# A change to a kernel

A Trainium2 kernel in Tile for eight cores. Each change is traced through the code before it is run; then its result is given, and at the end why.

## The inputs

From the reference program:

~~~python
kernel_name = 'mk_adj_resnorm_d2_adj_r2_9cea06'
~~~

The reference program's inputs, by name, type and shape, before any split over the cores:

~~~text
x: bfloat16 [4096, 128]
adj: bfloat16 [4096, 4096]
L0_gnn_W1: bfloat16 [128, 128]
L0_gnn_b1: bfloat16 [128]
L0_gnn_W2: bfloat16 [128, 128]
L0_gnn_b2: bfloat16 [128]
L1_gnn_W1: bfloat16 [128, 128]
L1_gnn_b1: bfloat16 [128]
L1_gnn_W2: bfloat16 [128, 128]
L1_gnn_b2: bfloat16 [128]
~~~

## The kernel

This version passes the check below.

~~~python
from concourse import mybir, bass
F32 = mybir.dt.float32
BF = mybir.dt.bfloat16
F16 = mybir.dt.float16
I32 = mybir.dt.int32
U32 = mybir.dt.uint32
ACTF = mybir.ActivationFunctionType
ALU = mybir.AluOpType
AX = mybir.AxisListType
BETA = 2.0 ** -10
def input_shard_spec():
    s = (("core_a", "core_b", "hbm"), None)
    return {"x": s, "adj": s}
def kernel(tc, ins, outs):
    nc = tc.nc
    out = outs[0]
    te, ve, se, ge = nc.tensor, nc.vector, nc.scalar, nc.gpsimd
    with tc.sbuf_pool(name="sb", bufs=1) as sb, tc.psum_pool(name="ps", bufs=1) as pp, tc.tile_pool(
        name="dr", bufs=1, space=bass.MemoryType.DRAM
    ) as dr:
        A = sb.tile([128, 3, 4096], BF, name="A")
        AT = sb.tile([128, 8, 4, 512], BF, name="AT")
        xs = sb.tile([128, 4, 128], BF, name="xs")
        wts = {k: sb.tile([128, 128], BF, name=k) for k in ("L0_gnn_W1", "L0_gnn_W2", "L1_gnn_W1", "L1_gnn_W2")}
        Y1 = sb.tile([128, 4, 8, 128], F16, name="Y1")
        Z = sb.tile([128, 4, 8, 128], F16, name="Z")
        R = sb.tile([128, 8, 4, 128], BF, name="R")
        Y2 = sb.tile([128, 4, 8, 129], BF, name="Y2")
        X1 = sb.tile([128, 4, 8, 128], BF, name="X1")
        H2 = sb.tile([128, 4, 8, 128], BF, name="H2")
        FIN = sb.tile([128, 8, 4, 128], BF, name="FIN")
        T = dr.tile([4096, 128], BF, name="T")
        K = [sb.tile([128, 4, 1024], F32, name="K%d" % i) for i in range(2)]
        with tc.collective(
            replica_groups=[list(range(8))],
            shared_outs=[Y1[:], Z[:], R[:], Y2[:], X1[:], H2[:], FIN[:], T[:]],
            sems=29,
        ) as cc, tc.manual_schedule():
            sems = list(cc.sems)
            def bcast(dst, src, pat, acq=None):
                s = sems.pop(0)
                inc = cc.remote_dma_broadcast_einops(dst, src, remote_sem=s, repeat=pat)
                cc.wait_inc(s, inc, acquire=[dst if acq is None else acq])
            def big(dt=F32, n=1024):
                return pp.tile([128, n], dt, name="big", tag="big", bufs=2)
            def misc(dt=F32, n=512):
                return pp.tile([128, n], dt, name="misc", tag="misc", bufs=2)
            def acc():
                return pp.tile([128, 512], F32, name="acc", tag="acc", bufs=2)
            xv = ins["x"][:, :].rearrange("(p t) f -> p t f", p=128)
            av = ins["adj"][:, :].rearrange("(p t) j -> p t j", p=128)
            se.preload_act_table_set("natural_log_exp_and_others")
            se.dma_start(out=xs[:], in_=xv)
            brow = {k: sb.tile([1, 128], BF, name=k + "r") for k in ("L0_gnn_b1", "L0_gnn_b2", "L1_gnn_b2")}
            b1c0 = sb.tile([128, 1], BF, name="b1c0")
            for k in ("L0_gnn_W1", "L0_gnn_W2"):
                se.dma_start(out=wts[k][:], in_=ins[k][:, :])
            for k in brow:
                se.dma_start(out=brow[k][:], in_=ins[k][:].unsqueeze(0))
            pieces = [(t, h * 2048, 2048) for t in range(3) for h in range(2)] + [(3, q * 1024, 1024) for q in range(4)]
            def At(t, c0):
                if t == 3:
                    return A[:, 0 if c0 < 2048 else 1, (c0 % 2048):(c0 % 2048) + 1024]
                return A[:, t, c0:c0 + 2048]
            for t, c0, n in pieces[:6]:
                nc.sync.dma_start(out=At(t, c0), in_=av[:, t, c0:c0 + n])
            def load_last():
                for t, c0, n in pieces[6:]:
                    nc.sync.dma_start(out=At(t, c0), in_=av[:, t, c0:c0 + n])
                nc.sync.dma_start(out=b1c0[:], in_=ins["L1_gnn_b1"][:].unsqueeze(1))
                for k in ("L1_gnn_W1", "L1_gnn_W2"):
                    nc.sync.dma_start(out=wts[k][:], in_=ins[k][:, :])
            zero = sb.tile([128, 512], BF, name="zero")
            ve.memset(zero[:], 0.0)
            onesb = sb.tile([128, 128], BF, name="onesb")
            ve.memset(onesb[:], 1.0)
            def warm(n):
                junkp = misc()
                for _ in range(n):
                    te.matmul(junkp[:], lhsT=zero[:, 0:128], rhs=zero[:], start=True, stop=True)
            warm(9)
            dif = sb.tile([128, 128], I32, name="dif")
            ge.iota(dif[:], pattern=[[1, 128]], base=0, channel_multiplier=-1)
            idb = sb.tile([128, 128], BF, name="idb")
            ve.tensor_scalar(idb[:], dif[:], 0.0, None, ALU.is_equal)
            idh = sb.tile([128, 128], F16, name="idh")
            ve.tensor_copy(out=idh[:], in_=idb[:])
            negb = sb.tile([128, 128], BF, name="negb")
            ve.memset(negb[:], -1.0)
            ve.memset(R[:], 0.0)
            eps5 = sb.tile([128, 1], F32, name="eps5")
            ve.memset(eps5[:], 1e-5)
            ion = sb.tile([128, 128], I32, name="ion")
            ge.iota(ion[:], pattern=[[1, 128]], base=0, channel_multiplier=0)
            ionb = sb.tile([128, 128], BF, name="ionb")
            ioh = sb.tile([128, 32], I32, name="ioh")
            ge.iota(ioh[:], pattern=[[1, 4], [512, 8]], base=0, channel_multiplier=0)
            iohf = sb.tile([128, 32], F32, name="iohf")
            for i in range(2):
                ge.iota(K[i][:].rearrange("p a b -> p (a b)").bitcast(U32), pattern=[[1, 4], [512, 8], [4, 128]], base=0,
                        channel_multiplier=0)
            xT = sb.tile([128, 512], BF, name="xT")
            xw1 = sb.tile([128, 4, 128], F32, name="xw1")
            xw2 = sb.tile([128, 4, 129], BF, name="xw2")
            xb = sb.tile([128, 4, 128], F32, name="xb")
            b1bc = sb.tile([128, 128], F32, name="b1bc")
            b1c = sb.tile([128, 1], F32, name="b1c")
            b2k = sb.tile([128, 128], BF, name="b2k")
            def xside1():
                m = misc(BF, 1024)
                for t in range(4):
                    te.transpose(m[:, t * 128:(t + 1) * 128], xs[:, t, :], idb[:])
                ve.tensor_copy(out=xT[:], in_=m[:, 0:512])
            def xside2():
                m = misc()
                for t in range(4):
                    te.matmul(m[:, t * 128:(t + 1) * 128], lhsT=xT[:, t * 128:(t + 1) * 128], rhs=wts["L0_gnn_W1"][:],
                              start=(t == 0), stop=(t == 3), skip_group_check=True)
                ve.tensor_copy(out=xw1[:].rearrange("p t f -> p (t f)"), in_=m[:])
            def xside2b():
                m = misc()
                for t in range(4):
                    te.matmul(m[:, t * 128:(t + 1) * 128], lhsT=xT[:, t * 128:(t + 1) * 128], rhs=wts["L0_gnn_W2"][:],
                              start=(t == 0), stop=(t == 3), skip_group_check=True)
                ve.tensor_copy(out=xw2[:, :, 0:128], in_=m[:].rearrange("p (t f) -> p t f", t=4))
                ve.memset(xw2[:, :, 128], 1.0)
            def xside3():
                m = misc()
                for i, k in enumerate(("L0_gnn_b1", "L0_gnn_b2", "L1_gnn_b2")):
                    te.matmul(m[:, i * 128:(i + 1) * 128], lhsT=onesb[0:1, :], rhs=brow[k][:], start=(i == 0),
                              stop=(i == 2), skip_group_check=True)
                ve.tensor_copy(out=b1bc[:], in_=m[:, 0:128])
                for t in range(4):
                    ve.tensor_tensor(xb[:, t, :], m[:, 128:256], xs[:, t, :], ALU.add)
                ve.tensor_scalar(b2k[:], m[:, 256:384], 1.0 / 128, None, ALU.mult)
                ve.tensor_copy(out=ionb[:], in_=ion[:])
                ve.tensor_copy(out=iohf[:], in_=ioh[:])
            deg = sb.tile([128, 4], F32, name="deg")
            degp = sb.tile([128, 3, 2], F32, name="degp")
            ld = sb.tile([128, 4], F32, name="ld")
            d = sb.tile([128, 4], F32, name="d")
            y1 = sb.tile([128, 4, 128], F16, name="y1")
            def piece(t, c0, n):
                ptt = big(BF, 2048)
                for q in range(n // 128):
                    a, tj = q // 4, q % 4
                    te.transpose(ptt[:, q * 128:(q + 1) * 128], At(t, c0)[:, a * 512 + tj:a * 512 + 512:4], idb[:])
                def evac(eng, a, m):
                    o = AT[:, c0 // 512 + a:c0 // 512 + a + m, :, t * 128:(t + 1) * 128]
                    i = ptt[:, a * 512:(a + m) * 512].rearrange("p (a b c) -> p a b c", a=m, b=4)
                    if eng is se:
                        se.activation(out=o, in_=i, func=ACTF.Copy)
                    else:
                        ve.tensor_copy(out=o, in_=i)
                if t == 3 and c0 == 3072:
                    evac(ve, 0, 1)
                    evac(se, 1, 1)
                else:
                    for a in range(0, n // 512, 2):
                        evac(ve, a, 2)
            def accum(t, c0, n):
                junk = sb.tile([128, 2048], BF, name="junk", tag="junk", bufs=1)
                se.activation(out=junk[:], in_=At(t, c0), func=ACTF.Copy,
                              accum_out=degp[:, t, c0 // 2048:c0 // 2048 + 1])
            def degree(t):
                if t < 3:
                    se.activation(out=ld[:, t:t + 1], in_=degp[:, t, 0:1], func=ACTF.Ln, bias=degp[:, t, 1:2])
                else:
                    pd = misc()
                    for r in range(8):
                        for tj in range(4):
                            te.matmul(pd[:, 0:1], lhsT=AT[:, r, tj, t * 128:(t + 1) * 128], rhs=onesb[:, 0:1],
                                      start=(r == 0 and tj == 0), stop=(r == 7 and tj == 3))
                    se.activation(out=ld[:, t:t + 1], in_=pd[:, 0:1], func=ACTF.Ln)
                se.activation(out=d[:, t:t + 1], in_=ld[:, t:t + 1], func=ACTF.Exp, scale=-0.5)
                se.activation(out=y1[:, t, :], in_=xw1[:, t, :], func=ACTF.Copy, scale=d[:, t:t + 1])
                bcast(Y1[:, t, :, :], y1[:, t, :], "R p f -> S p R f")
                if t < 3:
                    ge.tensor_tensor(deg[:, t:t + 1], degp[:, t, 0:1], degp[:, t, 1:2], ALU.add)
                else:
                    ve.tensor_copy(out=deg[:, t:t + 1], in_=pd[:, 0:1])
            a1 = [acc(), acc()]
            def reg(a, t):
                return a[t % 2][:, (t // 2) * 128:(t // 2 + 1) * 128]
            def lap(a, Y, t, tj, start=False, stop=False):
                for r in range(8):
                    te.matmul(a(t), lhsT=AT[:, r, tj, t * 128:(t + 1) * 128],
                              rhs=Y[:, tj, r, 0:128], start=start and r == 0, stop=stop and r == 7,
                              skip_group_check=True)
            def lap1(t, tj):
                lap(lambda t: reg(a1, t), Y1, t, tj, start=(tj == 0 and t < 2), stop=(tj == 3))
            accum(*pieces[0])
            accum(*pieces[1])
            piece(*pieces[0])
            xside1()
            xside2()
            piece(*pieces[1])
            degree(0)
            accum(*pieces[2])
            accum(*pieces[3])
            piece(*pieces[2])
            xside2b()
            piece(*pieces[3])
            load_last()
            degree(1)
            accum(*pieces[4])
            accum(*pieces[5])
            xside3()
            piece(*pieces[4])
            piece(*pieces[5])
            degree(2)
            lap1(0, 0)
            lap1(1, 0)
            for i in range(6, 10):
                piece(*pieces[i])
            lap1(2, 0)
            degree(3)
            bcast(T[:, :].rearrange("(r p t) f -> r p t f", r=8, t=4), xw2[:, :, 0:128], "R p t f -> S R p t f", T[:, :])
            ve.tensor_copy(out=b1c[:], in_=b1c0[:])
            lap1(3, 0)
            for tj in range(1, 3):
                for t in range(4):
                    lap1(t, tj)
            zv = sb.tile([128, 4, 128], F32, name="zv")
            zn = sb.tile([128, 4, 128], F16, name="zn")
            zT = sb.tile([128, 4, 128], F16, name="zT")
            z2 = sb.tile([128, 4, 128], F16, name="z2")
            sq = sb.tile([128, 4], F32, name="sq")
            hm = sb.tile([128, 4, 3], BF, name="hm")
            r1 = sb.tile([128, 4], F32, name="r1")
            rT = sb.tile([3, 4, 128], BF, name="rT")
            cs = sb.tile([128, 4], F32, name="cs")
            al = sb.tile([128, 4], F32, name="al")
            nb = sb.tile([128, 4], F32, name="nb")
            ncs = sb.tile([128, 4], F32, name="ncs")
            def z_v(t):
                c = slice(t, t + 1)
                ve.scalar_tensor_tensor(zv[:, t, :], reg(a1, t), d[:, c], b1bc[:], ALU.mult, ALU.add)
            def z_n(t):
                ve.scalar_tensor_tensor(zn[:, t, :], zv[:, t, :], 0.1, zv[:, t, :], ALU.mult, ALU.max)
                junk = sb.tile([128, 128], F32, name="zsq", tag="zsq", bufs=2)
                se.activation(out=junk[:], in_=zn[:, t, :], func=ACTF.Square, accum_out=sq[:, t:t + 1])
            def z_t(t):
                zp[t] = misc(F16, 1024)
                te.transpose(zp[t][:, 0:128], zn[:, t, :], idh[:])
            def z_s(t):
                ve.tensor_copy(out=zT[:, t, :], in_=zp[t][:, 0:128])
                se.activation(out=z2[:, t, :], in_=zp[t][:, 0:128], func=ACTF.Copy, scale=2.0)
                bcast(Z[:, t, :, :], zT[:, t, :], "R p c -> S p R c")
            def sq_split(a, b):
                c = slice(a, b)
                ve.tensor_copy(out=hm[:, c, 0], in_=sq[:, c])
                ve.tensor_tensor(r1[:, c], sq[:, c], hm[:, c, 0], ALU.subtract)
                ve.tensor_copy(out=hm[:, c, 1], in_=r1[:, c])
                ve.tensor_tensor(hm[:, c, 2], r1[:, c], hm[:, c, 1], ALU.subtract)
            def sq_send(a, b):
                pr = misc(BF, 1024)
                for t in range(a, b):
                    te.transpose(pr[0:3, t * 128:(t + 1) * 128], hm[:, t, :], idb[:])
                ve.tensor_copy(out=rT[:, a:b, :].rearrange("p a b -> p (a b)"), in_=pr[0:3, a * 128:b * 128])
                bcast(R[0:3, :, a:b, :], rT[:, a:b, :], "R p t c -> S p R t c")
            def key_scale(a, b):
                c = slice(a, b)
                ve.tensor_scalar(cs[:, c], sq[:, c], mu[:], 1e-18, ALU.add, ALU.add)
                ve.reciprocal(al[:, c], cs[:, c])
                ge.tensor_scalar(ncs[:, c], cs[:, c], -1.0, None, ALU.mult)
                ve.scalar_tensor_tensor(nb[:, c], al[:, c], -1.0, sq[:, c], ALU.mult, ALU.mult)
                ve.tensor_scalar(nb[:, c], nb[:, c], -BETA, None, ALU.add)
            zp = {}
            mu = sb.tile([128, 1], F32, name="mu")
            mj = sb.tile([128, 4], F32, name="mj")
            lap1(0, 3)
            z_v(0)
            lap1(1, 3)
            z_n(0)
            z_v(1)
            z_n(1)
            lap1(2, 3)
            z_t(0)
            z_s(0)
            z_v(2)
            z_n(2)
            lap1(3, 3)
            z_t(1)
            z_s(1)
            z_v(3)
            z_t(2)
            z_n(3)
            z_s(2)
            z_t(3)
            sq_split(0, 3)
            z_s(3)
            sq_send(0, 3)
            pm = misc()
            te.matmul(pm[:, 0:3], lhsT=onesb[:], rhs=hm[:, 0:3, 0], start=True, stop=True)
            se.activation(out=mj[:, 0:3], in_=pm[:, 0:3], func=ACTF.Copy, accum_out=mu[:], scale=1.0 / (384 * 16))
            key_scale(0, 3)
            sq_split(3, 4)
            key_scale(3, 4)
            xg = A[:, 0, 0:2048].rearrange("p (a b c) -> p a b c", a=4, b=4)
            oh = A[:, 0, 2048:4096].rearrange("p (a b c) -> p a b c", a=4, b=4)
            eh = sb.tile([128, 16, 32], BF, name="eh")
            d2 = sb.tile([128, 4], F32, name="d2")
            S = sb.tile([128, 4, 4], F32, name="S")
            y2 = sb.tile([128, 4, 129], BF, name="y2")
            vv, v8 = {}, {}
            lab = sb.tile([128, 16], U32, name="lab")
            lp = sb.tile([128, 16], U32, name="lp")
            lh = sb.tile([128, 16], U32, name="lh")
            lpf = sb.tile([128, 16], F32, name="lpf")
            lhf = sb.tile([128, 16], F32, name="lhf")
            s1 = sb.tile([128, 4, 4], F32, name="s1")
            ls = sb.tile([128, 4, 4], F32, name="ls")
            sr = sb.tile([128, 4, 4], F32, name="sr")
            ss = sb.tile([128, 4], F32, name="ss")
            l2 = sb.tile([128, 4], F32, name="l2")
            noh = A[:, 2, 0:2048].rearrange("p (a b) -> p a b", a=16)
            def gram(t, tj):
                k16 = K[t % 2][:].rearrange("p a b -> p (a b)").bitcast(F16)
                g = big()
                for e in range(2):
                    te.matmul(g[:, e * 512:(e + 1) * 512], lhsT=z2[:, t, :],
                              rhs=Z[:, tj, 4 * e:4 * e + 4, :].rearrange("p a b -> p (a b)"), start=True, stop=False)
                for e in range(2):
                    te.matmul(g[:, e * 512:(e + 1) * 512], lhsT=negb[:], rhs=R[:, 4 * e:4 * e + 4, tj, :], start=False,
                              stop=True)
                se.activation(out=k16[:, tj * 2048 + 1:(tj + 1) * 2048:2], in_=g[:], func=ACTF.Identity,
                              bias=nb[:, t:t + 1], scale=al[:, t:t + 1])
                if tj == 0:
                    vv[t] = sb.tile([128, 4, 8], F32, name="vv", tag="vv", bufs=2)
                ve.max(out=vv[t][:, tj, :], in_=K[t % 2][:, tj, :])
                if tj == 3:
                    v8[t] = sb.tile([128, 8], F32, name="v8", tag="v8", bufs=2)
                    ve.max(out=v8[t][:], in_=vv[t][:].rearrange("p a b -> p (a b)"))
            def post_v8(t):
                c = slice(t, t + 1)
                ve.tensor_scalar(s1[:, t, :], v8[t][:].bitcast(F16)[:, 1:8:2], BETA, ncs[:, c], ALU.add, ALU.mult)
                ve.tensor_scalar(lab[:, 4 * t:4 * t + 4], v8[t][:].bitcast(U32)[:, 0:4], 0xFFF, None, ALU.bitwise_and)
                ve.tensor_scalar(s1[:, t, :], s1[:, t, :], 0.0, 1e-10, ALU.max, ALU.add)
            def gather(t, ks=range(4)):
                for k in ks:
                    ge.indirect_dma_start(out=xg[:, t, k, :], out_offset=None, in_=T[:, :],
                                          in_offset=bass.IndirectOffsetOnAxis(ap=lab[:, 4 * t + k:4 * t + k + 1], axis=0))
            def pa(t, i):
                c = slice(t, t + 1)
                if i == 0:
                    se.activation(out=ls[:, t, :], in_=s1[:, t, :], func=ACTF.Ln)
                elif i == 1:
                    se.activation(out=sr[:, t, :], in_=ls[:, t, :], func=ACTF.Exp, scale=0.5)
                elif i == 2:
                    se.activation(out=S[:, t, :], in_=sr[:, t, :], func=ACTF.Exp, scale=-0.5, accum_out=ss[:, c])
                elif i == 3:
                    se.activation(out=l2[:, c], in_=ss[:, c], func=ACTF.Ln, bias=deg[:, c])
                elif i == 4:
                    se.activation(out=d2[:, c], in_=l2[:, c], func=ACTF.Exp, scale=-0.5)
            def send_y2(t, eng):
                if eng is se:
                    se.activation(out=y2[:, t, :], in_=xw2[:, t, :], func=ACTF.Copy, scale=d2[:, t:t + 1])
                else:
                    eng.tensor_scalar(y2[:, t, :], xw2[:, t, :], d2[:, t:t + 1], None, ALU.mult)
                bcast(Y2[:, t, :, :], y2[:, t, :], "R p f -> S p R f")
            a2 = [acc(), acc()]
            todo2 = [(tj, t, r) for tj in range(3) for t in range(4) for r in range(8)]
            def lap2(n):
                for tj, t, r in todo2[:n]:
                    te.matmul(reg(a2, t), lhsT=AT[:, r, tj, t * 128:(t + 1) * 128], rhs=Y2[:, tj, r, 0:128],
                              start=(tj == 0 and r == 0 and t < 2), stop=False, skip_group_check=True)
                del todo2[:n]
            for t in range(4):
                for c in range(4):
                    gram(t, c)
                    if t == 0 and c == 0:
                        sq_send(3, 4)
                    if t and c == 0:
                        post_v8(t - 1)
                    if t > 1 and c == 0:
                        pa(t - 2, 3)
                        pa(t - 2, 4)
                        send_y2(t - 2, ge)
                    if t and c:
                        pa(t - 1, c - 1)
                    if t and c == 1:
                        gather(t - 1, range(3 if t == 3 else 4))
                    if (t, c) >= (2, 3):
                        lap2(5)
            pa(2, 3)
            pa(2, 4)
            send_y2(2, se)
            gather(2, range(3, 4))
            post_v8(3)
            for i in range(5):
                pa(3, i)
            gather(3, range(1))
            send_y2(3, se)
            gather(3, range(1, 4))
            lap2(64 - 25)
            ve.tensor_scalar(lp[:], lab[:], 2, 127, ALU.logical_shift_right, ALU.bitwise_and)
            ve.tensor_scalar(lh[:], lab[:], 0xE03, None, ALU.bitwise_and)
            ve.tensor_copy(out=lpf[:], in_=lp[:])
            ve.tensor_copy(out=lhf[:], in_=lh[:])
            def one_hot(t, eng):
                for q in range(4 * t, 4 * t + 4):
                    ve.tensor_scalar(noh[:, q, :], ionb[:], lpf[:, q:q + 1], None, ALU.is_equal)
                m = misc(BF, 1024)
                for k in range(4):
                    te.transpose(m[:, k * 128:(k + 1) * 128], noh[:, 4 * t + k, :], idb[:])
                o = oh[:, t, :, :].rearrange("p k i -> p (k i)")
                if eng is se:
                    se.activation(out=o, in_=m[:, 0:512], func=ACTF.Copy)
                else:
                    ve.tensor_copy(out=o, in_=m[:, 0:512])
            one_hot(0, se)
            one_hot(1, se)
            lap2(16)
            one_hot(2, se)
            one_hot(3, se)
            lap2(16)
            ve.tensor_tensor(eh[:], iohf[:].unsqueeze(1).broadcast_to([128, 16, 32]),
                             lhf[:].unsqueeze(2).broadcast_to([128, 16, 32]), ALU.is_equal)
            ve.tensor_tensor(eh[:], eh[:], S[:].rearrange("p t k -> p (t k)").unsqueeze(2).broadcast_to([128, 16, 32]),
                             ALU.mult)
            wm = sb.tile([128, 16, 32], BF, name="wm")
            w = sb.tile([128, 16], F32, name="w")
            ml = misc()
            for q in range(16):
                te.matmul(ml[:, q * 32:(q + 1) * 32], lhsT=oh[:, q // 4, q % 4, :], rhs=Y2[:, :, :, 128],
                          start=(q == 0), stop=(q == 15), skip_group_check=True)
            dws = A[:, 1, 0:2048].rearrange("p (a b) -> p a b", a=16)
            def w_m(hh):
                hs = slice(hh * 8, hh * 8 + 8)
                ve.tensor_tensor(wm[:, hs, :], ml[:, hh * 256:(hh + 1) * 256].rearrange("p (a b) -> p a b", a=8),
                                 eh[:, hs, :], ALU.mult)
            def w_r(hh):
                hs = slice(hh * 8, hh * 8 + 8)
                ve.tensor_reduce(w[:, hs], wm[:, hs, :], AX.X, ALU.add)
            def w_d(t):
                for q in range(4 * t, 4 * t + 4):
                    if q in (2, 3, 6, 7, 11, 15):
                        se.activation(out=dws[:, q, :], in_=idb[:], func=ACTF.Copy, scale=w[:, q:q + 1])
                    else:
                        (ge if q in (10, 14) else ve).tensor_scalar(dws[:, q, :], idb[:], w[:, q:q + 1], None, ALU.mult)
            w_m(0)
            w_m(1)
            w_r(0)
            w_r(1)
            for t in range(4):
                w_d(t)
            todo2 += [(3, t, r) for t in range(4) for r in range(8)]
            lap2(32)
            for t in range(4):
                for k in range(4):
                    te.matmul(reg(a2, t), lhsT=dws[:, 4 * t + k, :], rhs=xg[:, t, k, :], start=False,
                              stop=(t > 1 and k == 3), skip_group_check=True)
            rt = sb.tile([128, 4, 128], F32, name="rt")
            x1 = sb.tile([128, 4, 128], BF, name="x1")
            x1f = sb.tile([128, 4, 128], F32, name="x1f")
            st = sb.tile([128, 4, 6], F32, name="st")
            mv = sb.tile([128, 4, 2], F32, name="mv")
            lv = sb.tile([128, 4], F32, name="lv")
            rstd = sb.tile([128, 4], F32, name="rstd")
            def ln_r(t):
                ve.scalar_tensor_tensor(rt[:, t, :], reg(a2, t), d2[:, t:t + 1], xb[:, t, :],
                                        ALU.mult, ALU.add)
            def ln_s(t):
                ve.bn_stats(st[:, t, :], rt[:, t, :])
            def ln_g(t):
                ve.bn_aggr(mv[:, t, :], st[:, t, :])
                se.activation(out=lv[:, t:t + 1], in_=mv[:, t, 1:2], func=ACTF.Ln, bias=eps5[:])
                se.activation(out=rstd[:, t:t + 1], in_=lv[:, t:t + 1], func=ACTF.Exp, scale=-0.5)
            nmr = sb.tile([128, 4], F32, name="nmr")
            def ln_b(t):
                if t < 3:
                    ve.scalar_tensor_tensor(nmr[:, t:t + 1], mv[:, t, 0:1], -1.0, rstd[:, t:t + 1], ALU.mult, ALU.mult)
                    se.activation(out=x1[:, t, :], in_=rt[:, t, :], func=ACTF.Identity, bias=nmr[:, t:t + 1],
                                  scale=rstd[:, t:t + 1])
                else:
                    ve.tensor_scalar(x1[:, t, :], rt[:, t, :], mv[:, t, 0:1], rstd[:, t:t + 1], ALU.subtract, ALU.mult)
                bcast(X1[:, t, :, :], x1[:, t, :], "R p f -> S p R f")
            ln_r(0)
            ln_s(0)
            ln_r(1)
            ln_g(0)
            ln_s(1)
            ln_r(2)
            ln_g(1)
            ln_b(0)
            ln_s(2)
            ln_r(3)
            ln_g(2)
            ln_b(1)
            ln_s(3)
            ln_g(3)
            ln_b(2)
            ln_b(3)
            for t in range(4):
                ve.tensor_scalar(x1f[:, t, :], rt[:, t, :], mv[:, t, 0:1], rstd[:, t:t + 1], ALU.subtract, ALU.mult)
            warm(9)
            def two():
                b = big()
                return [b[:, 0:512], b[:, 512:1024]]
            a3 = two() + two()
            a3b = sb.tile([128, 512], BF, name="a3b")
            hT = sb.tile([128, 512], BF, name="hT")
            h2 = sb.tile([128, 4, 128], BF, name="h2")
            ph1 = misc()
            ph2 = misc()
            def lapT(a, Y, t, tj):
                for r in range(8):
                    te.matmul(a[t][:, 0:128], lhsT=Y[:, tj, r, :],
                              rhs=AT[:, r, tj, t * 128:(t + 1) * 128], start=(tj == 0 and r == 0), stop=(tj == 3 and r == 7),
                              skip_group_check=True)
            def h_a(t):
                c = slice(t * 128, (t + 1) * 128)
                ve.tensor_copy(out=a3b[:, c], in_=a3[t][:, 0:128])
            def h_b(t):
                c = slice(t * 128, (t + 1) * 128)
                te.matmul(ph1[:, c], lhsT=wts["L1_gnn_W1"][:], rhs=a3b[:, c], start=(t == 0), stop=(t == 3),
                          skip_group_check=True)
                se.activation(out=hT[:, c], in_=ph1[:, c], func=ACTF.Relu, bias=b1c[:])
            def h_c(t):
                c = slice(t * 128, (t + 1) * 128)
                te.matmul(ph2[:, c], lhsT=hT[:, c], rhs=wts["L1_gnn_W2"][:], start=(t == 0), stop=(t == 3),
                          skip_group_check=True)
                ve.tensor_copy(out=h2[:, t, :], in_=ph2[:, c])
                bcast(H2[:, t, :, :], h2[:, t, :], "R p f -> S p R f")
            for tj in range(3):
                for t in range(2):
                    lapT(a3, X1, t, tj)
            lapT(a3, X1, 0, 3)
            h_a(0)
            lapT(a3, X1, 1, 3)
            h_a(1)
            h_b(0)
            for tj in range(4):
                lapT(a3, X1, 2, tj)
                if tj == 0:
                    h_c(0)
                    h_b(1)
                if tj == 1:
                    h_c(1)
            h_a(2)
            for tj in range(4):
                lapT(a3, X1, 3, tj)
                if tj == 0:
                    h_b(2)
                if tj == 1:
                    h_c(2)
            h_a(3)
            a4 = [acc(), acc()] + two()
            def lap4(t, tj):
                if tj == 0:
                    te.matmul(a4[t][:, 0:128], lhsT=onesb[:], rhs=b2k[:], start=True, stop=False,
                              skip_group_check=True)
                lap(lambda t: a4[t][:, 0:128], H2, t, tj, stop=(tj == 3))
            ro = sb.tile([128, 4, 128], F32, name="ro")
            fo = sb.tile([128, 4, 128], BF, name="fo")
            st2 = sb.tile([128, 4, 6], F32, name="st2")
            mv2 = sb.tile([128, 4, 2], F32, name="mv2")
            lv2 = sb.tile([128, 4], F32, name="lv2")
            rs2 = sb.tile([128, 4], F32, name="rs2")
            ov = out[:, :].rearrange("(r p t) f -> p r t f", r=8, t=4)
            def fin_r(t):
                ve.scalar_tensor_tensor(ro[:, t, :], a4[t][:, 0:128], 0.0, x1f[:, t, :], ALU.max, ALU.add)
            def fin_s(t):
                ve.bn_stats(st2[:, t, :], ro[:, t, :])
            def fin_g(t):
                ve.bn_aggr(mv2[:, t, :], st2[:, t, :])
                se.activation(out=lv2[:, t:t + 1], in_=mv2[:, t, 1:2], func=ACTF.Ln, bias=eps5[:])
                se.activation(out=rs2[:, t:t + 1], in_=lv2[:, t:t + 1], func=ACTF.Exp, scale=-0.5)
            def fin_f(t):
                ve.tensor_scalar(fo[:, t, :], ro[:, t, :], mv2[:, t, 0:1], rs2[:, t:t + 1], ALU.subtract, ALU.mult)
            def fin_send(t, n):
                bcast(FIN[:, :, t:t + n, :], fo[:, t:t + n, :], "R p t f -> S p R t f")
            def fin_out(t):
                nc.sync.dma_start(out=ov[:, :, t:t + 2, :], in_=FIN[:, :, t:t + 2, :])
            lap4(0, 0)
            h_b(3)
            lap4(1, 0)
            h_c(3)
            for tj in range(1, 3):
                for t in range(2):
                    lap4(t, tj)
            lap4(0, 3)
            fin_r(0)
            fin_s(0)
            fin_g(0)
            lap4(1, 3)
            fin_r(1)
            fin_s(1)
            fin_g(1)
            fin_f(0)
            fin_f(1)
            fin_send(0, 2)
            fin_out(0)
            for t in range(2, 4):
                for tj in range(4):
                    lap4(t, tj)
                fin_r(t)
                fin_s(t)
                fin_g(t)
                fin_f(t)
                fin_send(t, 1)
            fin_out(2)
~~~

## The check

Each version is built for the chip and then run in the instruction-level simulator with its race detector on. The run must end, and the outputs must be finite and agree with the reference within bounds. A version can fail by a data race, a semaphore race, a deadlock, NaN or inf, wrong values, a read of memory that it has not written, or a refusal by the build. The simulator fills memory that was never written with NaN and refuses most reads of bytes that still belong to an earlier tile. Tile gives a tile its slot at its first write; tiles of one tag take their slots in the order in which the code first writes them, while other ready work may be reordered; a deadlock over slots is found when the kernel is built.

## Change 1, to the kernel above

~~~diff
--- before.py
+++ after.py
@@ -122,25 +122,28 @@
                 for t in range(4):
                     te.matmul(m[:, t * 128:(t + 1) * 128], lhsT=xT[:, t * 128:(t + 1) * 128], rhs=wts["L0_gnn_W2"][:],
                               start=(t == 0), stop=(t == 3), skip_group_check=True)
-                ve.tensor_copy(out=xw2[:, :, 0:128], in_=m[:].rearrange("p (t f) -> p t f", t=4))
-                ve.memset(xw2[:, :, 128], 1.0)
+                ge.tensor_copy(out=xw2[:, :, 0:128], in_=m[:].rearrange("p (t f) -> p t f", t=4))
+                ge.memset(xw2[:, :, 128], 1.0)
             def xside3():
                 m = misc()
                 for i, k in enumerate(("L0_gnn_b1", "L0_gnn_b2", "L1_gnn_b2")):
                     te.matmul(m[:, i * 128:(i + 1) * 128], lhsT=onesb[0:1, :], rhs=brow[k][:], start=(i == 0),
                               stop=(i == 2), skip_group_check=True)
+                return m
+            def xside4(m):
                 ve.tensor_copy(out=b1bc[:], in_=m[:, 0:128])
                 for t in range(4):
                     ve.tensor_tensor(xb[:, t, :], m[:, 128:256], xs[:, t, :], ALU.add)
                 ve.tensor_scalar(b2k[:], m[:, 256:384], 1.0 / 128, None, ALU.mult)
                 ve.tensor_copy(out=ionb[:], in_=ion[:])
                 ve.tensor_copy(out=iohf[:], in_=ioh[:])
+                ve.tensor_copy(out=b1c[:], in_=b1c0[:])
             deg = sb.tile([128, 4], F32, name="deg")
             degp = sb.tile([128, 3, 2], F32, name="degp")
             ld = sb.tile([128, 4], F32, name="ld")
             d = sb.tile([128, 4], F32, name="d")
             y1 = sb.tile([128, 4, 128], F16, name="y1")
-            def piece(t, c0, n):
+            def piece(t, c0, n, mid=None):
                 ptt = big(BF, 2048)
                 for q in range(n // 128):
                     a, tj = q // 4, q % 4
@@ -158,6 +161,8 @@
                 else:
                     for a in range(0, n // 512, 2):
                         evac(ve, a, 2)
+                        if a == 0 and mid is not None:
+                            mid()
             def accum(t, c0, n):
                 junk = sb.tile([128, 2048], BF, name="junk", tag="junk", bufs=1)
                 se.activation(out=junk[:], in_=At(t, c0), func=ACTF.Copy,
@@ -193,8 +198,7 @@
             accum(*pieces[1])
             piece(*pieces[0])
             xside1()
-            xside2()
-            piece(*pieces[1])
+            piece(*pieces[1], mid=xside2)
             degree(0)
             accum(*pieces[2])
             accum(*pieces[3])
@@ -205,19 +209,20 @@
             degree(1)
             accum(*pieces[4])
             accum(*pieces[5])
-            xside3()
             piece(*pieces[4])
+            mb = xside3()
             piece(*pieces[5])
             degree(2)
             lap1(0, 0)
             lap1(1, 0)
-            for i in range(6, 10):
+            for i in range(6, 9):
                 piece(*pieces[i])
             lap1(2, 0)
+            piece(*pieces[9])
+            lap1(3, 0)
             degree(3)
             bcast(T[:, :].rearrange("(r p t) f -> r p t f", r=8, t=4), xw2[:, :, 0:128], "R p t f -> S R p t f", T[:, :])
-            ve.tensor_copy(out=b1c[:], in_=b1c0[:])
-            lap1(3, 0)
+            xside4(mb)
             for tj in range(1, 3):
                 for t in range(4):
                     lap1(t, tj)
@@ -243,60 +248,91 @@
             def z_t(t):
                 zp[t] = misc(F16, 1024)
                 te.transpose(zp[t][:, 0:128], zn[:, t, :], idh[:])
-            def z_s(t):
-                ve.tensor_copy(out=zT[:, t, :], in_=zp[t][:, 0:128])
-                se.activation(out=z2[:, t, :], in_=zp[t][:, 0:128], func=ACTF.Copy, scale=2.0)
-                bcast(Z[:, t, :, :], zT[:, t, :], "R p c -> S p R c")
-            def sq_split(a, b):
+            def sq_split(a, b, i):
                 c = slice(a, b)
-                ve.tensor_copy(out=hm[:, c, 0], in_=sq[:, c])
-                ve.tensor_tensor(r1[:, c], sq[:, c], hm[:, c, 0], ALU.subtract)
-                ve.tensor_copy(out=hm[:, c, 1], in_=r1[:, c])
-                ve.tensor_tensor(hm[:, c, 2], r1[:, c], hm[:, c, 1], ALU.subtract)
-            def sq_send(a, b):
+                if i == 0:
+                    ve.tensor_copy(out=hm[:, c, 0], in_=sq[:, c])
+                elif i == 1:
+                    ve.tensor_tensor(r1[:, c], sq[:, c], hm[:, c, 0], ALU.subtract)
+                elif i == 2:
+                    ve.tensor_copy(out=hm[:, c, 1], in_=r1[:, c])
+                else:
+                    ve.tensor_tensor(hm[:, c, 2], r1[:, c], hm[:, c, 1], ALU.subtract)
+            def sq_t(a, b):
                 pr = misc(BF, 1024)
                 for t in range(a, b):
                     te.transpose(pr[0:3, t * 128:(t + 1) * 128], hm[:, t, :], idb[:])
+                return pr
+            def sq_send(a, b, pr):
                 ve.tensor_copy(out=rT[:, a:b, :].rearrange("p a b -> p (a b)"), in_=pr[0:3, a * 128:b * 128])
                 bcast(R[0:3, :, a:b, :], rT[:, a:b, :], "R p t c -> S p R t c")
-            def key_scale(a, b):
+            def key_scale(a, b, i):
                 c = slice(a, b)
-                ve.tensor_scalar(cs[:, c], sq[:, c], mu[:], 1e-18, ALU.add, ALU.add)
-                ve.reciprocal(al[:, c], cs[:, c])
-                ge.tensor_scalar(ncs[:, c], cs[:, c], -1.0, None, ALU.mult)
-                ve.scalar_tensor_tensor(nb[:, c], al[:, c], -1.0, sq[:, c], ALU.mult, ALU.mult)
-                ve.tensor_scalar(nb[:, c], nb[:, c], -BETA, None, ALU.add)
+                if i == 0:
+                    ve.tensor_scalar(cs[:, c], sq[:, c], mu[:], 1e-18, ALU.add, ALU.add)
+                    ge.tensor_scalar(ncs[:, c], cs[:, c], -1.0, None, ALU.mult)
+                elif i == 1:
+                    ve.reciprocal(al[:, c], cs[:, c])
+                elif i == 2:
+                    ve.scalar_tensor_tensor(nb[:, c], al[:, c], -1.0, sq[:, c], ALU.mult, ALU.mult)
+                else:
+                    ve.tensor_scalar(nb[:, c], nb[:, c], -BETA, None, ALU.add)
             zp = {}
             mu = sb.tile([128, 1], F32, name="mu")
             mj = sb.tile([128, 4], F32, name="mj")
+            def z_e(t):
+                ve.tensor_copy(out=zT[:, t, :], in_=zp[t][:, 0:128])
+                se.activation(out=z2[:, t, :], in_=zp[t][:, 0:128], func=ACTF.Copy, scale=2.0)
+            def z_b(t):
+                bcast(Z[:, t, :, :], zT[:, t, :], "R p c -> S p R c")
+            def warm_big(n):
+                j = big()
+                for _ in range(n):
+                    te.matmul(j[:, 0:512], lhsT=zero[:, 0:128], rhs=zero[:], start=True, stop=True)
             lap1(0, 3)
             z_v(0)
             lap1(1, 3)
             z_n(0)
             z_v(1)
+            lap1(2, 3)
             z_n(1)
-            lap1(2, 3)
             z_t(0)
-            z_s(0)
+            z_e(0)
+            z_b(0)
             z_v(2)
-            z_n(2)
             lap1(3, 3)
             z_t(1)
-            z_s(1)
+            z_e(1)
+            z_n(2)
+            sq_split(0, 2, 0)
             z_v(3)
+            sq_split(0, 2, 1)
             z_t(2)
             z_n(3)
-            z_s(2)
+            sq_split(0, 2, 2)
+            z_e(2)
+            sq_split(0, 2, 3)
+            warm_big(1)
             z_t(3)
-            sq_split(0, 3)
-            z_s(3)
-            sq_send(0, 3)
+            pr = sq_t(0, 2)
             pm = misc()
-            te.matmul(pm[:, 0:3], lhsT=onesb[:], rhs=hm[:, 0:3, 0], start=True, stop=True)
-            se.activation(out=mj[:, 0:3], in_=pm[:, 0:3], func=ACTF.Copy, accum_out=mu[:], scale=1.0 / (384 * 16))
-            key_scale(0, 3)
-            sq_split(3, 4)
-            key_scale(3, 4)
+            te.matmul(pm[:, 0:2], lhsT=onesb[:], rhs=hm[:, 0:2, 0], start=True, stop=True)
+            warm_big(3)
+            sq_split(2, 4, 0)
+            z_e(3)
+            sq_send(0, 2, pr)
+            z_b(1)
+            z_b(2)
+            se.activation(out=mj[:, 0:2], in_=pm[:, 0:2], func=ACTF.Copy, accum_out=mu[:], scale=1.0 / (256 * 16))
+            sq_split(2, 4, 1)
+            key_scale(0, 2, 0)
+            sq_split(2, 4, 2)
+            key_scale(0, 2, 1)
+            sq_split(2, 4, 3)
+            key_scale(0, 2, 2)
+            key_scale(0, 2, 3)
+            for i in range(4):
+                key_scale(2, 4, i)
             xg = A[:, 0, 0:2048].rearrange("p (a b c) -> p a b c", a=4, b=4)
             oh = A[:, 0, 2048:4096].rearrange("p (a b c) -> p a b c", a=4, b=4)
             eh = sb.tile([128, 16, 32], BF, name="eh")
@@ -370,19 +406,22 @@
                 for c in range(4):
                     gram(t, c)
                     if t == 0 and c == 0:
-                        sq_send(3, 4)
+                        pr = sq_t(2, 4)
+                        sq_send(2, 4, pr)
+                        z_b(3)
                     if t and c == 0:
                         post_v8(t - 1)
-                    if t > 1 and c == 0:
-                        pa(t - 2, 3)
-                        pa(t - 2, 4)
+                    if t and c >= 2:
+                        pa(t - 1, c - 2)
+                    if t > 1 and c < 3:
+                        pa(t - 2, c + 2)
+                    if t > 1 and c == 2:
                         send_y2(t - 2, ge)
-                    if t and c:
-                        pa(t - 1, c - 1)
                     if t and c == 1:
                         gather(t - 1, range(3 if t == 3 else 4))
-                    if (t, c) >= (2, 3):
+                    if (t, c) >= (3, 0):
                         lap2(5)
+            pa(2, 2)
             pa(2, 3)
             pa(2, 4)
             send_y2(2, se)
@@ -393,7 +432,7 @@
             gather(3, range(1))
             send_y2(3, se)
             gather(3, range(1, 4))
-            lap2(64 - 25)
+            lap2(64 - 20)
             ve.tensor_scalar(lp[:], lab[:], 2, 127, ALU.logical_shift_right, ALU.bitwise_and)
             ve.tensor_scalar(lh[:], lab[:], 0xE03, None, ALU.bitwise_and)
             ve.tensor_copy(out=lpf[:], in_=lp[:])
@@ -426,31 +465,6 @@
                 te.matmul(ml[:, q * 32:(q + 1) * 32], lhsT=oh[:, q // 4, q % 4, :], rhs=Y2[:, :, :, 128],
                           start=(q == 0), stop=(q == 15), skip_group_check=True)
             dws = A[:, 1, 0:2048].rearrange("p (a b) -> p a b", a=16)
-            def w_m(hh):
-                hs = slice(hh * 8, hh * 8 + 8)
-                ve.tensor_tensor(wm[:, hs, :], ml[:, hh * 256:(hh + 1) * 256].rearrange("p (a b) -> p a b", a=8),
-                                 eh[:, hs, :], ALU.mult)
-            def w_r(hh):
-                hs = slice(hh * 8, hh * 8 + 8)
-                ve.tensor_reduce(w[:, hs], wm[:, hs, :], AX.X, ALU.add)
-            def w_d(t):
-                for q in range(4 * t, 4 * t + 4):
-                    if q in (2, 3, 6, 7, 11, 15):
-                        se.activation(out=dws[:, q, :], in_=idb[:], func=ACTF.Copy, scale=w[:, q:q + 1])
-                    else:
-                        (ge if q in (10, 14) else ve).tensor_scalar(dws[:, q, :], idb[:], w[:, q:q + 1], None, ALU.mult)
-            w_m(0)
-            w_m(1)
-            w_r(0)
-            w_r(1)
-            for t in range(4):
-                w_d(t)
-            todo2 += [(3, t, r) for t in range(4) for r in range(8)]
-            lap2(32)
-            for t in range(4):
-                for k in range(4):
-                    te.matmul(reg(a2, t), lhsT=dws[:, 4 * t + k, :], rhs=xg[:, t, k, :], start=False,
-                              stop=(t > 1 and k == 3), skip_group_check=True)
             rt = sb.tile([128, 4, 128], F32, name="rt")
             x1 = sb.tile([128, 4, 128], BF, name="x1")
             x1f = sb.tile([128, 4, 128], F32, name="x1f")
@@ -458,47 +472,80 @@
             mv = sb.tile([128, 4, 2], F32, name="mv")
             lv = sb.tile([128, 4], F32, name="lv")
             rstd = sb.tile([128, 4], F32, name="rstd")
+            nmr = sb.tile([128, 4], F32, name="nmr")
+            def w_m(t):
+                hs = slice(t * 4, t * 4 + 4)
+                ve.tensor_tensor(wm[:, hs, :], ml[:, t * 128:(t + 1) * 128].rearrange("p (a b) -> p a b", a=4),
+                                 eh[:, hs, :], ALU.mult)
+            def w_r(t):
+                hs = slice(t * 4, t * 4 + 4)
+                ve.tensor_reduce(w[:, hs], wm[:, hs, :], AX.X, ALU.add)
+            def w_d(t):
+                for k, eng in enumerate((ve, se, se, ve) if t == 0 else (ve, se, ge, ve)):
+                    q = 4 * t + k
+                    if eng is se:
+                        se.activation(out=dws[:, q, :], in_=idb[:], func=ACTF.Copy, scale=w[:, q:q + 1])
+                    else:
+                        eng.tensor_scalar(dws[:, q, :], idb[:], w[:, q:q + 1], None, ALU.mult)
+            def mm2(t):
+                for r in range(8):
+                    te.matmul(reg(a2, t), lhsT=AT[:, r, 3, t * 128:(t + 1) * 128], rhs=Y2[:, 3, r, 0:128],
+                              start=False, stop=False, skip_group_check=True)
+                for k in range(4):
+                    te.matmul(reg(a2, t), lhsT=dws[:, 4 * t + k, :], rhs=xg[:, t, k, :], start=False,
+                              stop=(t > 1 and k == 3), skip_group_check=True)
             def ln_r(t):
-                ve.scalar_tensor_tensor(rt[:, t, :], reg(a2, t), d2[:, t:t + 1], xb[:, t, :],
-                                        ALU.mult, ALU.add)
+                ve.scalar_tensor_tensor(rt[:, t, :], reg(a2, t), d2[:, t:t + 1], xb[:, t, :], ALU.mult, ALU.add)
             def ln_s(t):
                 ve.bn_stats(st[:, t, :], rt[:, t, :])
             def ln_g(t):
                 ve.bn_aggr(mv[:, t, :], st[:, t, :])
                 se.activation(out=lv[:, t:t + 1], in_=mv[:, t, 1:2], func=ACTF.Ln, bias=eps5[:])
                 se.activation(out=rstd[:, t:t + 1], in_=lv[:, t:t + 1], func=ACTF.Exp, scale=-0.5)
-            nmr = sb.tile([128, 4], F32, name="nmr")
             def ln_b(t):
-                if t < 3:
-                    ve.scalar_tensor_tensor(nmr[:, t:t + 1], mv[:, t, 0:1], -1.0, rstd[:, t:t + 1], ALU.mult, ALU.mult)
-                    se.activation(out=x1[:, t, :], in_=rt[:, t, :], func=ACTF.Identity, bias=nmr[:, t:t + 1],
-                                  scale=rstd[:, t:t + 1])
-                else:
-                    ve.tensor_scalar(x1[:, t, :], rt[:, t, :], mv[:, t, 0:1], rstd[:, t:t + 1], ALU.subtract, ALU.mult)
+                ve.scalar_tensor_tensor(nmr[:, t:t + 1], mv[:, t, 0:1], -1.0, rstd[:, t:t + 1], ALU.mult, ALU.mult)
+                se.activation(out=x1[:, t, :], in_=rt[:, t, :], func=ACTF.Identity, bias=nmr[:, t:t + 1],
+                              scale=rstd[:, t:t + 1])
                 bcast(X1[:, t, :, :], x1[:, t, :], "R p f -> S p R f")
+            w_m(0)
+            w_m(1)
+            w_r(0)
+            w_d(0)
+            w_r(1)
+            w_d(1)
+            mm2(0)
+            w_m(2)
             ln_r(0)
+            mm2(1)
+            w_r(2)
             ln_s(0)
+            w_m(3)
+            ln_g(0)
+            w_d(2)
             ln_r(1)
-            ln_g(0)
+            mm2(2)
+            ln_b(0)
             ln_s(1)
+            w_r(3)
+            ln_g(1)
+            w_d(3)
             ln_r(2)
-            ln_g(1)
-            ln_b(0)
+            mm2(3)
+            ln_b(1)
             ln_s(2)
             ln_r(3)
             ln_g(2)
-            ln_b(1)
             ln_s(3)
+            ln_b(2)
             ln_g(3)
-            ln_b(2)
             ln_b(3)
             for t in range(4):
                 ve.tensor_scalar(x1f[:, t, :], rt[:, t, :], mv[:, t, 0:1], rstd[:, t:t + 1], ALU.subtract, ALU.mult)
-            warm(9)
+            warm(4)
             def two():
                 b = big()
                 return [b[:, 0:512], b[:, 512:1024]]
-            a3 = two() + two()
+            a3 = [acc()] + two() + [acc()]
             a3b = sb.tile([128, 512], BF, name="a3b")
             hT = sb.tile([128, 512], BF, name="hT")
             h2 = sb.tile([128, 4, 128], BF, name="h2")
@@ -524,29 +571,26 @@
                 ve.tensor_copy(out=h2[:, t, :], in_=ph2[:, c])
                 bcast(H2[:, t, :, :], h2[:, t, :], "R p f -> S p R f")
             for tj in range(3):
-                for t in range(2):
+                for t in range(3):
                     lapT(a3, X1, t, tj)
             lapT(a3, X1, 0, 3)
             h_a(0)
             lapT(a3, X1, 1, 3)
             h_a(1)
             h_b(0)
-            for tj in range(4):
-                lapT(a3, X1, 2, tj)
-                if tj == 0:
-                    h_c(0)
-                    h_b(1)
-                if tj == 1:
-                    h_c(1)
+            lapT(a3, X1, 2, 3)
             h_a(2)
-            for tj in range(4):
-                lapT(a3, X1, 3, tj)
-                if tj == 0:
-                    h_b(2)
-                if tj == 1:
-                    h_c(2)
+            h_c(0)
+            h_b(1)
+            lapT(a3, X1, 3, 0)
+            h_c(1)
+            h_b(2)
+            lapT(a3, X1, 3, 1)
+            h_c(2)
+            lapT(a3, X1, 3, 2)
+            lapT(a3, X1, 3, 3)
             h_a(3)
-            a4 = [acc(), acc()] + two()
+            a4 = [acc()] + two() + [acc()]
             def lap4(t, tj):
                 if tj == 0:
                     te.matmul(a4[t][:, 0:128], lhsT=onesb[:], rhs=b2k[:], start=True, stop=False,
~~~

### Trace

1. The diff, in order.
   - `xside2b`: its two `xw2` writes move from `ve` to `ge`; the input `m` has tag misc.
   - `xside3` is split, with the evacuation in `xside4(mb)` after `degree(3)`; the `b1c` copy moves there too.
   - `piece` gains `mid`; `xside2` runs between the two evacuations of piece 1.
   - `lap1(3, 0)` and piece 9 change places relative to `degree(3)`.
   - The z phase: `z_s` becomes `z_e` and `z_b`. `sq_split` and `key_scale` go in steps over columns 0:2 and 2:4. `mu` averages 256 rows, and `warm_big` uses tag big.
   - The gram loop: `pa` is shifted, and `lap2(5)` starts at (3, 0).
   - `w_m`, `w_r`, `w_d`, `mm2` and the `ln_*` helpers are interleaved per t.
   - `a3` and `a4` become `[acc()] + two() + [acc()]`.

2. Is the new engine legal in `xside2b`? The lines are `m = misc()`, four matmuls into `m[:, t * 128:(t + 1) * 128]`, then `ge.tensor_copy(out=xw2[:, :, 0:128], in_=m[:].rearrange("p (t f) -> p t f", t=4))`. `misc` returns `pp.tile([128, n], dt, name="misc", ...)`, and `pp` is `tc.psum_pool(name="ps", bufs=1)`. So `m` is a [128, 512] fp32 tile of 2048 bytes per partition, one PSUM bank. `ge` is `nc.gpsimd`, named outright, so no engine choice can move the copy elsewhere. The Trainium skill's page "PSUM — Partial Sum Buffer" says GpSimd has neither read nor write access to PSUM, and that an op on it with a PSUM operand fails the compiler back end's verifier. The operand is illegal on every schedule. The call at `xside2b()` after `piece(*pieces[2])` is unconditional.

3. Does the second moved line share the problem? `ge.memset(xw2[:, :, 128], 1.0)` writes only SBUF, and is legal. The remaining `ge` work touches SBUF alone, for example `ncs` from `cs`, `dws` from `idb` and `w`, and `deg` from `degp`. In the new `w_d`, `ge` takes k = 2 for t = 1..3, reading `idb` and `w`, both SBUF. The fault is confined to the one copy.

4. Can holding `mb` starve the misc tag? After `xside3()` the code asks for misc next in `degree(3)` (`pd`). `degree(2)` takes the Ln branch with no misc tile, and `piece` uses big. Two slots hold `mb` and `pd`. `pd` needs the slot of `xside2b`'s tile, whose only reader is the copy of step 2. `xside4(mb)` then frees the other slot. No cycle arises from this hold.

5. Do `b1bc`, `xb`, `ionb`, `iohf` and `b1c` still have their writer before the first read? `b1bc` is first read in `z_v(0)`, after `xside4`. `xb` is read in `ln_r`, `b1c` in `h_b`, `ionb` in `one_hot`, `iohf` in the `eh` compare. All follow. `xw1` is written inside `piece(*pieces[1], mid=xside2)`, before `degree(0)` reads it.

6. Does the misc rotation in the z phase form a cycle? The order is zp0, zp1, zp2, zp3, pr, pm. pr takes the slot of zp2, freed by `z_e(2)`. pm takes the slot of zp3, whose readers in `z_e(3)` are written after the matmul into pm. Those readers sit on `ve` and `se`. Before them `ve` has `sq_split(2, 4, 0)`, which needs `sq`, and none needs pm. TensorE waits on them at the matmul into pm, and they do not wait on that matmul. The `mj` activation follows `z_e(3)` on `se`. The slot wait resolves.

7. Are `sq` and `hm` complete before their reads? `sq_split(0, 2, 0)` follows `z_n(1)`, and `sq_split(2, 4, 0)` follows `z_n(3)`. pm reads `hm[:, 0:2, 0]`, written by step 0 of the first split. `sq_t(2, 4)` in the loop follows `sq_split(2, 4, 3)`. `z_b(3)` is issued after gram(0, 0), which reads `Z[:, 0, ...]` only; the later grams follow it.

8. Does the `pa` chain keep its order? For t = 1, c = 2, 3 give pa(0, 0) and pa(0, 1). For t = 2, c = 0, 1, 2 give pa(0, 2), pa(0, 3), pa(0, 4), then `send_y2(0, ge)`. For t = 3 the same holds for tile 1. Then pa(2, 0) and pa(2, 1) run in the loop, and pa(2, 2..4) after it. Each index occurs once and in order.

9. Does the second Laplacian count out? `todo2` starts at 3·4·8 = 96. The loop takes 4·5 = 20, then 44, 16 and 16, in total 96. `mm2` adds the tj = 3 part, 8 matmuls per t, plus the 4 gathered ones. The first five-matmul groups are tj = 0, after Y2's tile 0 was sent at (2, 2). Nothing is dropped or taken twice.

10. Do the remote semaphores still fit? Broadcasts: Y1 4, T 1, Z 4, R 2, Y2 4, X1 4, H2 4, FIN 3, in total 26, against `sems=29`. The number is the same as before.

11. Do the new `a3` and `a4` layouts collide? `a3` takes two acc slots, reused from `a2` after `ln_r`, and one big tile of two banks. `a4[1]` and `a4[2]` are separate 2 KiB halves of one big tile, so their starts lie in separate banks. `a4[0]` waits for `h_a(0)` to free its slot, which is issued earlier. This closes.

12. Weighing: the reordering holds up in every place followed. The GpSimd read of the PSUM tile in `xside2b` depends on no timing and comes before any run. The forecast is a refusal by the build on that operand.

Verdict before the run: the build refuses it (chance of passing: 2 in 100).

### Result

The version was refused by the build.

~~~text
ValueError: I-276 (InstTensorCopy): ins[0], tensor 'misc_271', is in PSUM, which the Pool engine (nc.gpsimd) cannot read or write, and the compiler refuses it. Issue this instruction on nc.vector or nc.scalar, or give it a tensor in SBUF
~~~

## Why change 1 failed

Another version passed the same check. Against the failing version:

~~~diff
--- before.py
+++ after.py
@@ -122,7 +122,7 @@
                 for t in range(4):
                     te.matmul(m[:, t * 128:(t + 1) * 128], lhsT=xT[:, t * 128:(t + 1) * 128], rhs=wts["L0_gnn_W2"][:],
                               start=(t == 0), stop=(t == 3), skip_group_check=True)
-                ge.tensor_copy(out=xw2[:, :, 0:128], in_=m[:].rearrange("p (t f) -> p t f", t=4))
+                ve.tensor_copy(out=xw2[:, :, 0:128], in_=m[:].rearrange("p (t f) -> p t f", t=4))
                 ge.memset(xw2[:, :, 128], 1.0)
             def xside3():
                 m = misc()
@@ -203,7 +203,6 @@
             accum(*pieces[2])
             accum(*pieces[3])
             piece(*pieces[2])
-            xside2b()
             piece(*pieces[3])
             load_last()
             degree(1)
@@ -221,6 +220,7 @@
             piece(*pieces[9])
             lap1(3, 0)
             degree(3)
+            xside2b()
             bcast(T[:, :].rearrange("(r p t) f -> r p t f", r=8, t=4), xw2[:, :, 0:128], "R p t f -> S R p t f", T[:, :])
             xside4(mb)
             for tj in range(1, 3):
~~~

The refused instruction is the moved evacuation in `xside2b`: `ge.tensor_copy(out=xw2[:, :, 0:128], in_=m[:].rearrange("p (t f) -> p t f", t=4))`. Its source `m` comes from `misc()`, which allocates from `pp`, opened by `tc.psum_pool`, and `ge` is `nc.gpsimd`. The message names an `InstTensorCopy` whose `ins[0]`, `misc_271`, is in PSUM, which the Pool engine cannot read or write. It gives no source line, but this is the only copy the change puts on `ge`, and its input carries that tag. The rule is stated in the message and in the Trainium skill's page "PSUM — Partial Sum Buffer", which denies GpSimd any PSUM access. In the kernel before the change, the same copy ran on `ve`, an engine that may read PSUM.

The repair line `ve.tensor_copy(out=xw2[:, :, 0:128], ...)` cures the fault by giving the read to a legal engine. `ge.memset(xw2[:, :, 128], 1.0)` stays, since it writes SBUF only. Moving the `xside2b()` call after `degree(3)` changes when the copy is issued, not its operands, so it is not needed against this message.

On a chip. The build refuses this version, so no program exists and nothing reaches a chip.

The trace in hindsight. The forecast was right. Step 2 decided it: `misc` allocates in PSUM, `ge` is `nc.gpsimd`, and the call is unconditional.

Step 10 is true. The sequence calls `z_b(0)`, `z_b(1)`, `z_b(2)` and `z_b(3)`, so Z 4 holds, and 4 + 1 + 4 + 2 + 4 + 4 + 4 + 3 = 26 holds as well; the step therefore stands.

Step 1 is wrong on one point: piece 9 comes before `degree(3)` in both versions and only moves behind `lap1(2, 0)`, while `lap1(3, 0)` alone crosses `degree(3)`. Step 3 says that the remaining `ge` work touches SBUF alone, but `gather` on `ge` reads `T`, which is in DRAM; none of that work touches PSUM, so its conclusion holds. The other version passing with the reordered z phase, the `lap2` split and the new `a3` and `a4` settles steps 5 to 11 for the simulator. Step 4's slot order is settled only for the moved `xside2b()`; with the call at its earlier place it is not run.

To carry over. When a change moves an evacuation to GpSimd, look up the pool of every operand: a tile from `tc.psum_pool` cannot be read or written there, while an SBUF memset beside it can.
